# A change to a kernel

A Trainium2 kernel in raw Bass for eight cores. Each change is traced through the code before it is run; then its result is given, and at the end why.

## The inputs

From the reference program:

~~~python
kernel_name = 'mk_adaln_d1_jaxref_2048_691d61'
~~~

The reference program's inputs, by name, type and shape, before any split over the cores:

~~~text
L0_attn_x: float32 [4, 2048, 2048]
L0_attn_Wq: float32 [2048, 2048]
L0_attn_Wk: float32 [2048, 2048]
L0_attn_Wv: float32 [2048, 2048]
L0_attn_Wg: float32 [2048, 48]
L0_attn_Wo: float32 [2048, 2048]
L0_ffn_w_gating: float32 [2, 2048, 8192]
L0_ffn_w_linear: float32 [8192, 2048]
L0_c: float32 [4, 2048]
L0_wmod: float32 [2048, 12288]
~~~

## The kernel

This version passes the check below. Parts that the changes do not touch are left out, as marked.

~~~python
import numpy as np
import ml_dtypes
import concourse.bass as bass
import concourse.mybir as mybir
from concourse.bass_utils import run_bass_kernel_spmd
F32 = mybir.dt.float32
BF16 = mybir.dt.bfloat16
U8 = mybir.dt.uint8
ALU = mybir.AluOpType
AF = mybir.ActivationFunctionType
AX = mybir.AxisListType
BF = ml_dtypes.bfloat16
H, HD, D, NT, OT = 16, 128, 2048, 2048, 1024
NDC = 16
NHC = 64
KAPPA = float(HD) ** -0.5
INVIS = -2097152.0
THR_MIN = -1048576.0
CUR = 4194304.0
KEEP = 2.0 ** 127
EPS = 1e-5
def _cmp_row(b):
    return 32 * (b // 8) + 16 + b % 8
def _blocks(s):
    own = [2 * j + s for j in range(8)]
    oth = [2 * j for j in range(8)] if s == 1 else [15] + [2 * j - 1 for j in range(1, 8)]
    return own, oth
def _perm_ids(s):
    own, oth = _blocks(s)
    return np.concatenate([np.arange(b * 128, b * 128 + 128) for b in own + oth])
def _consts_for_parity(s):
    perm = _perm_ids(s)
# ... lines 33 to 37 left out
    c["cosk"] = np.tile(ck, (2, 1)).astype(BF)
# ... lines 39 to 56 left out
    Z = np.zeros((128, 128), np.float32)
# ... lines 58 to 60 left out
    c["tri"] = (KEEP * (tk <= tq).astype(np.float32)).astype(BF)
    return c
MOD_ORDER = [x for dc in range(16) for x in (16 + dc, dc)] + list(range(32, 96))
def _stage(ins):
    x = np.asarray(ins["L0_attn_x"], dtype=np.float32)
    def f32(n):
        return np.asarray(ins[n], np.float32)
    qkv = np.stack([f32("L0_attn_W" + n).reshape(16, 128, 16, 128) for n in "qkv"])
    wm = f32("L0_wmod").reshape(16, 128, 96, 128)[:, :, MOD_ORDER, :]
# ... lines 70 to 82 left out
    for core in range(8):
# ... lines 84 to 90 left out
        m["cT"] = np.ascontiguousarray(f32("L0_c")[b].reshape(16, 128).T)
        maps.append(m)
    return maps
def _slots():
    out = []
    for g in range(2):
        c0 = 4 * g
        for o in (0, 8):
            out.append((g, [(o + c0, 0, 512, 0)]))
        for o in (0, 8):
            out.append((g, [(o + c0 + 1, 128, 384, 0), (o + c0 + 3, 384, 128, 384)]))
        out.append((g, [(c0 + 2, 256, 256, 0), (8 + c0 + 2, 256, 256, 256)]))
        if g == 1:
            for o in (0, 8):
                for c in range(4):
                    out.append((g, [(o + c, 0, 512, 0)]))
    return out
SLOTS = _slots()
NSL = len(SLOTS)
LAST_OF_G = {max(i for i, s in enumerate(SLOTS) if s[0] == g): g for g in range(2)}
BAND = {5 * g + k: [(jl, a, 8 * a + jl) for jl, a in b]
        for g in range(2) for k, b in enumerate([[(0, 0)], [(0, 1)], [(1, 0), (3, 0)],
                                                 [(1, 1), (3, 1)], [(2, 0), (2, 1)]])}
BSEQ = {p: k for k, p in enumerate(sorted(BAND))}
TRI_SEQ = {p: k for k, p in enumerate(p for p in sorted(BAND) if BAND[p][0][1] == 0)}
PV_AT = {4: [("W", 0), ("W", 1), ("W", 2), ("W", 3)], 5: [("W", 4), ("D", 0), ("D", 1)],
         6: [("D", 2), ("D", 3)], 7: [("D", 4)],
         9: [("W", 5), ("W", 6)], 10: [("W", 7), ("W", 8), ("W", 9)],
         11: [("D", 5), ("D", 6)], 12: [("D", 7), ("D", 8)], 13: [("D", 9), ("D", 10)],
         14: [("D", 11), ("D", 12)], 15: [("D", 13)], 16: [("D", 14)], 17: [("D", 15)],
         18: [("D", 16)], 19: [("D", 17)]}
G_END = {0: 7, 1: 19}
PV_FIRST = {3: [("W", 0), ("W", 1)], 4: [("W", 2), ("W", 3)], 5: [("W", 4)],
            7: [("D", 0), ("D", 1)], 8: [("D", 2), ("D", 3), ("D", 4)],
            10: [("W", 5), ("W", 6)], 11: [("W", 7), ("W", 8), ("W", 9)],
            12: [("D", 5), ("D", 6)], 13: [("D", 7), ("D", 8)], 14: [("D", 9), ("D", 10)],
            15: [("D", 11), ("D", 12)], 16: [("D", 13), ("D", 14)], 17: [("D", 15)],
            18: [("D", 16)], 19: [("D", 17)]}
G_END_FIRST = {0: 8, 1: 19}
MASK_AT = {}
for _p in range(NSL):
    MASK_AT.setdefault((2, 3, 4, 4, 5, 6, 7, 8)[_p] if _p < 8 else _p, []).append(_p)
MASK_FIRST = {5: [0], 6: [1, 2], 7: [3, 4], 8: [5, 6, 7, 8]}
MASK_FIRST.update({p: [p] for p in range(9, NSL)})
NP, NM = 8, 8
N_MM = {"Q": 16, "K": 16, "V": 64}
COST = {"Q": 1.0, "K": 1.0, "V": 0.26}
LATE_V = [("V", H - 1, 1), ("V", H - 1, 3)]
LATE_SLOTS = 5
def _long_tiles(h):
    n = h + 1
    if n == H:
        return LATE_V
    qk = [("Q", n, 0), ("Q", n, 1), ("K", n, 0), ("K", n, 1), ("K", n, 2), ("K", n, 3)]
    if n == H - 1:
        return qk + [("V", n, 0), ("V", n, 2)]
    return qk + [("V", n, 0), ("V", n, 1), ("V", n, 2), ("V", n, 3)]
def _small_at(h):
    n = h + 1
    at = {1 if h < H - 1 else LATE_SLOTS + 1: [("VC", h, 0)], 11: [("OT", h, 0)]}
    if h < 12:
        at[3 if h else 8] = [("MG", h, 0)]
        at[9 if h else 12] = [("MG", h, 1)]
    if h == 0:
        at[3] = [("T", 0, 0), ("T", 0, 1)]
    if h >= 1:
        at[5] = [("OT", h - 1, 1)]
    if n < H:
        at[14] = [("SC", n, 0)]
        at[17] = [("T", n, 0), ("T", n, 1)]
    return at
MG_OF = [("MG", c * 24 // 64 // 2, c * 24 // 64 % 2) for c in range(64)]
MG_BLOCKS = {t: [c for c in range(64) if MG_OF[c] == t] for t in MG_OF}
def _pace(h):
    tiles = _long_tiles(h)
    slow = 2 if h == H - 2 else 1
    costs = [COST[t[0]] * (slow if t[0] == "V" else 1) for t in tiles for _ in range(N_MM[t[0]])]
    ends = [int(x) for x in np.cumsum([N_MM[t[0]] for t in tiles])]
    total = sum(costs)
    nsl = NSL if h < H - 1 else LATE_SLOTS
    counts, done_at, i, acc = [], {}, 0, 0.0
    for p in range(NSL):
        n0 = i
        while i < len(costs) and (acc < total * (p + 1) / nsl - 1e-6 or p >= nsl - 1):
            acc += costs[i]
            i += 1
        counts.append(i - n0)
        done_at[p] = [t for t, en in zip(tiles, ends) if n0 < en <= i]
    return counts, done_at
PACE = [_pace(h) for h in range(H)]
SMALL = [_small_at(h) for h in range(H)]
START_TILES = [("Q", 0, 0), ("Q", 0, 1), ("K", 0, 0), ("K", 0, 1), ("K", 0, 2), ("K", 0, 3),
               ("V", 0, 0), ("V", 0, 1), ("GT", 0, 0), ("V", 0, 2), ("V", 0, 3),
               ("SC", 0, 0)]
PE_ORDER = list(START_TILES)
for _h in range(H):
    for _p in range(NSL):
        PE_ORDER.append(("S", _h, _p))
        PE_ORDER += SMALL[_h].get(_p, [])
        PE_ORDER += PACE[_h][1][_p]
PE_ORDER.append(("OT", H - 1, 1))
F_TILES = [t for t in PE_ORDER if t[0] != "S"]
F_NO = {t: i for i, t in enumerate(F_TILES)}
ACT_KINDS = ("Q", "K", "V", "VC", "OT", "T", "GT", "SC")
DVE_KINDS = ("MG", "SC")
ACT_NO, DVE_NO = {}, {}
for _t in F_TILES:
    if _t[0] in ACT_KINDS:
        ACT_NO[_t] = len(ACT_NO) + 1
    if _t[0] in DVE_KINDS:
        DVE_NO[_t] = len(DVE_NO) + 1
START_BANK = {("K", 0, 0): 0, ("K", 0, 1): 1, ("K", 0, 2): 2, ("K", 0, 3): 3,
              ("Q", 0, 0): 4, ("Q", 0, 1): 5}
F_BANK, F_BEFORE = {}, {}
_kf, _ks, _held = 0, 0, {}
for _t in PE_ORDER:
    if _t in START_BANK:
        F_BANK[_t] = START_BANK[_t]
    elif _t[0] in ("Q", "K", "V"):
        F_BANK[_t] = 6 + _kf % 2
        _kf += 1
    else:
        F_BANK[_t] = 4 + _ks % 2
        _ks += 1
    F_BEFORE[_t] = _held.get(F_BANK[_t])
    _held[F_BANK[_t]] = _t
def _rope_pos(h):
    at = {}
    for p in range(NSL):
        for t in PACE[h][1][p]:
            if t[0] in "QK" and t[2] % 2 == 1:
                at.setdefault(min(p + 2, NSL - 1), []).append(
                    0 if t[0] == "Q" else 1 + t[2] // 2)
    return at
WO_EARLY, WO_FROM = 6, 12
WO_COUNT = [0 if p < WO_FROM else WO_EARLY * 16 * (p - WO_FROM + 1) // (NSL - WO_FROM)
            - WO_EARLY * 16 * (p - WO_FROM) // (NSL - WO_FROM) for p in range(NSL)]
_cum = [sum(WO_COUNT[:p + 1]) for p in range(NSL)]
WO_DONE = {p: [u for u in range(WO_EARLY) if (_cum[p - 1] if p else 0) < 16 * (u + 1) <= _cum[p]]
           for p in range(NSL)}
_ot = F_BANK[("OT", H - 1, 1)]
WO_BANK = [6 + u % 2 if u < 8 else (9 - _ot, _ot, 6, 7)[u % 4] for u in range(32)]
WO_PRIOR = [max([v for v in range(u) if WO_BANK[v] == WO_BANK[u]], default=None) for u in range(32)]
STAT_AT = {}
_v = 0
for _u in range(8, 32):
    STAT_AT[_u] = []
    for _ in range(2):
        if _v <= _u - 2:
            STAT_AT[_u].append(_v)
            _v += 1
STAT_AT[32] = list(range(_v, 32))
UP_ORDER = [(hc, hf) for hf in range(2) for hc in range(4)] + \
           [(hc, hf) for hc in range(4, NHC) for hf in range(2)]
UP_NO = {u: k for k, u in enumerate(UP_ORDER)}
MOD_SLOT = [i % 8 for i in range(32)] + [(0, 1, 8, 9)[i % 4] for i in range(64)]
MOD_AFTER = {3: 0, 6: 1, 9: 2, 12: 3, 15: 4}
MOD_VAL, MOD_PRIOR = [], []
_cnt, _lastin = {}, {}
for _i, _s in enumerate(MOD_SLOT):
    _cnt[_s] = _cnt.get(_s, 0) + 16
    MOD_VAL.append(_cnt[_s])
    MOD_PRIOR.append(_lastin.get(_s))
    _lastin[_s] = _i
def build_nc():
    nc = bass.Bass("TRN2", target_bir_lowering=False)
    def din(name, shape, dt=F32):
        return nc.dram_tensor(name, list(shape), dt, kind="ExternalInput").ap()
    xtok = din("xtok", (NT, D))
    xoT = din("xoT", (128, NDC, OT))
    wqkv = din("wqkv", (H, 128, 3, NDC, 128))
    wo = din("wo", (NDC, 128, NDC, 128))
    wg = din("wg", (128, NDC, 48))
    wu = din("wu", (NHC, 128, 2, NDC, 128))
    wl = din("wl", (NDC, 128, NHC, 128))
    wmod = din("wmod", (96, 128, NDC, 128))
    cT = din("cT", (128, 16))
    cos_c = din("cosk", (128, NT), BF16)
    sin_c = din("sink", (128, NT), BF16)
    ident_c = din("ident", (128, 128), BF16)
    am_c = din("ameans", (128, 256), BF16)
    cmpadd_c = din("cmpadd", (128, 256), BF16)
    curadd_c = din("curadd", (128, 256), BF16)
    swam_c = din("swam", (128, 1024), BF16)
    tri_c = din("tri", (128, 128), BF16)
    outT = nc.dram_tensor("outT", [D, OT], F32, kind="ExternalOutput").ap()
    x2_dr = nc.dram_tensor("x2_dr", [128, NDC, OT], F32, kind="Internal").ap()
    sem = nc.alloc_semaphore
    c0_ld, c1_ld, wg_ld = sem("c0_ld"), sem("c1_ld"), sem("wg_ld")
    x_ld = [sem(f"x_ld{i}") for i in range(4)]
    wm_ld = [sem(f"wm_ld{i}") for i in range(10)]
    w_ld = [[sem(f"w_ld{i}_{k}") for k in range(3)] for i in range(2)]
    sw_ld = [sem(f"sw_ld{i}") for i in range(2)]
    wo_ld = [sem(f"wo_ld{i}") for i in range(NDC)]
    xo_ld = [sem(f"xo_ld{i}") for i in range(NDC)]
    wu_ld = [sem(f"wu_ld{i}") for i in range(4)]
    wl_ld = [sem(f"wl_ld{i}") for i in range(8)]
    x2r_ld = [sem(f"x2r_ld{i}") for i in range(2)]
    out_st = [sem(f"out_st{i}") for i in range(2)]
    x2_st = sem("x2_st")
    silu_e, silu_rdy = sem("silu_e"), sem("silu_rdy")
    dve_ln, st_rdy, act_ln, rs_rdy, nm_rdy = (
        sem("dve_ln"), sem("st_rdy"), sem("act_ln"), sem("rs_rdy"), sem("nm_rdy"))
    xn_rdy, xt_full, xt_evA, xt_evV = sem("xn_rdy"), sem("xt_full"), sem("xt_evA"), sem("xt_evV")
    gm_done, mod_ev, hsc_rdy, gate_e, gate_rdy = (
        sem("gm_done"), sem("mod_ev"), sem("hsc_rdy"), sem("gate_e"), sem("gate_rdy"))
    init_rdy = sem("init_rdy")
    f_full, f_evA, f_evV = sem("f_full"), sem("f_evA"), sem("f_evV")
    s_full, p_rdy, p_used = sem("s_full"), sem("p_rdy"), sem("p_used")
    pw_rdy, pw_used, tri_k = sem("pw_rdy"), sem("pw_used"), sem("tri_k")
    m_rdy, pm_rdy = sem("m_rdy"), sem("pm_rdy")
    o_done, cmp_rdy, cmb, cmb_k = sem("o_done"), sem("cmp_rdy"), sem("cmb"), sem("cmb_k")
    rope_mul, rope_done, kc_rdy = sem("rope_mul"), sem("rope_done"), sem("kc_rdy")
    pc_rdy, rank_k, tin_rdy = sem("pc_rdy"), sem("rank_k"), sem("tin_rdy")
# ... lines 305 to 312 left out
    AMAX = 210688
    arena = nc.alloc_sbuf_tensor("ARENA", [128, AMAX], U8)
    PS = nc.alloc_psum_tensor("PS", [128, 8, 512], F32)
    def V_(off, shape, dt):
        per = int(np.prod(shape[1:])) * mybir.dt.size(dt)
        assert off % 32 == 0 and off + per <= AMAX, (off, per)
        ap = arena[0:shape[0], off:off + per].bitcast(dt)
        if len(shape) > 2:
            names = [f"d{i}" for i in range(1, len(shape))]
            ap = ap.rearrange("p (" + " ".join(names) + ") -> p " + " ".join(names),
                              **{n: shape[i + 1] for i, n in enumerate(names)})
        return ap
    A, B, C, DD = 0, 65536, 131072, 163840
    hT = V_(A, [128, NDC, NT], BF16)
# ... lines 327 to 363 left out
    PW = V_(SC0 + 10496, [128, 4, 2, 128], BF16)
    SM = SC0 + 12800
# ... lines 366 to 378 left out
    XN_OFF = [B + 12288, B + 16384, B + 20480, B + 57472]
    xn = [V_(o, [128, D], BF16) for o in XN_OFF]
    WM_OFF = [DD + 16384 + 4096 * i for i in range(4)] + [B + 45184, B + 28672, B + 49280, B + 53376]
    WM_OFF += [C + 12288, C + 28672]
    wm_sb = [V_(o, [128, NDC, 128], BF16) for o in WM_OFF]
    WO_OFF = [DD + 16384, DD + 20480, A, A + 4096] + [A + 4096 * dc for dc in range(4, NDC)]
# ... lines 385 to 398 left out
    WL_OFF = [DD + 8192 * i for i in range(4)] + [C + 8192 * i for i in range(4)]
    wl_sb = [V_(o, [128, 32, 128], BF16) for o in WL_OFF]
    x2r = V_(SC0, [128, 2, OT], F32)
    def act_at(hc):
        return act_lo[:, hc, :] if hc < 32 else act_hi[:, hc - 32, :]
    def bank(b):
        return PS[:, b, :]
    OALL = PS[:, 0:4, :]
    NF = len(F_TILES)
    def sync_program(e):
        e.dma_start(out=csb, in_=cT).then_inc(c0_ld, 16)
        e.dma_start(out=ident, in_=ident_c).then_inc(c0_ld, 16)
        def load_x(t):
            if t >= 4:
                e.wait_ge(xn_rdy, t - 3)
            e.dma_start(out=x_sb[:, t % 4, :], in_=xtok[t * 128:(t + 1) * 128, :]
                        ).then_inc(x_ld[t % 4], 16)
# ... lines 416 to 421 left out
        def load_xo(dc):
            e.dma_start(out=x2[:, dc, :], in_=xoT[:, dc, :]).then_inc(xo_ld[dc], 16)
        def swap(p):
            h, i = p // 3, p % 3
            second = ("Q", h, 1) if i == 0 else ("K", h, 2 * i - 1)
            e.wait_ge(f_evA, ACT_NO[second])
            if p >= 2:
                e.wait_ge(rope_done, p - 1)
            e.dma_start(out=swp[0:64, p % 2, :], in_=raw[64:128, p % 2, :]
                        ).then_inc(sw_ld[p % 2], 16)
            e.dma_start(out=swp[64:128, p % 2, :], in_=raw[0:64, p % 2, :]
                        ).then_inc(sw_ld[p % 2], 16)
# ... lines 434 to 441 left out
        for dc in range(3, 6):
            load_xo(dc)
        e.wait_ge(s_full, NSL * (H - 1))
        load_xo(6)
        e.wait_ge(s_full, NSL * H)
        load_xo(7)
        load_xo(8)
# ... lines 449 to 459 left out
        def load_x2r(dc):
            if dc >= 2:
                e.wait_ge(out_st[dc % 2], 16 * (dc // 2))
            e.dma_start(out=x2r[:, dc % 2, :], in_=x2_dr[:, dc, :]).then_inc(x2r_ld[dc % 2], 16)
# ... lines 464 to 472 left out
    def gpsimd_program(e):
        def load_mod(c):
            if c >= 36:
                e.wait_ge(f_full, F_NO[MG_OF[c - 36]] + 1)
            elif MOD_PRIOR[c] is not None:
                e.wait_ge(gm_done, MOD_PRIOR[c] + 1)
            e.dma_start(out=wm_sb[MOD_SLOT[c]], in_=wmod[c]).then_inc(wm_ld[MOD_SLOT[c]], 16)
        def load_qkv(h):
            for part in range(3):
                e.dma_start(out=wqkv_sb[:, h % 2, part], in_=wqkv[h, :, part]
                            ).then_inc(w_ld[h % 2][part], 16)
# ... lines 484 to 492 left out
        for h in range(H):
            for c in MG_BLOCKS.get(("MG", h, 0), ()):
                load_mod(32 + c)
            if h + 2 < H:
                e.wait_ge(f_full, F_NO[("V", h, 3)] + 1)
                load_qkv(h + 2)
            for c in MG_BLOCKS.get(("MG", h, 1), ()):
                load_mod(32 + c)
        def load_wo(dc):
            e.dma_start(out=wo_sb[dc], in_=wo[dc]).then_inc(wo_ld[dc], 16)
# ... lines 503 to 508 left out
        def load_up(hc):
            e.dma_start(out=wu_sb[:, hc % 4], in_=wu[hc]).then_inc(wu_ld[hc % 4], 16)
# ... lines 511 to 517 left out
        def load_down(u):
            dc, part = u // 2, u % 2
            e.dma_start(out=wl_sb[u % 8], in_=wl[dc, :, part * 32:(part + 1) * 32, :]
                        ).then_inc(wl_ld[u % 8], 16)
# ... lines 522 to 527 left out
        for u in range(4, 32):
            if u >= 8 and u % 2 == 0:
                e.wait_ge(wl_used, (u - 8) // 2 + 1)
            elif u >= 8:
                e.wait_ge(dn_ps, u - 7)
            load_down(u)
    def tensor_program(e):
        def bank_free(t):
            b = F_BEFORE[t]
            if b is not None and b[0] == "S":
                e.wait_ge(p_rdy, b[1] * NSL + b[2] + 1)
            if b in ACT_NO:
                e.wait_ge(f_evA, ACT_NO[b])
            if b in DVE_NO:
                e.wait_ge(f_evV, DVE_NO[b])
        def proj_tile(t):
            kind, n, i = t
            bank_free(t)
            part = 0 if kind == "Q" else 1
            e.wait_ge(w_ld[n % 2][part], 16 * (n // 2 + 1))
            for dc in range(NDC):
                mm = e.matmul(bank(F_BANK[t]), wqkv_sb[:, n % 2, part, dc, :],
                              hT[:, dc, i * 512:(i + 1) * 512],
                              start=(dc == 0), stop=(dc == NDC - 1))
                if dc == NDC - 1:
                    mm.then_inc(f_full, 1)
                yield mm
        def v_tile(t):
# ... lines 556 to 558 left out
            for k in range(4):
                c = 4 * i + k
                for dc in range(NDC):
                    mm = e.matmul(bank(F_BANK[t])[:, k * 128:(k + 1) * 128],
                                  hT[:, dc, c * 128:(c + 1) * 128],
                                  wqkv_sb[:, n % 2, 2, dc, :],
                                  start=(dc == 0), stop=(dc == NDC - 1))
                    if k == 3 and dc == NDC - 1:
                        mm.then_inc(f_full, 1)
                    yield mm
        def vc_tile(t):
            h = t[1]
            bank_free(t)
            e.wait_ge(f_evA, ACT_NO[("V", h, 3)])
            for c in range(16):
                mm = e.matmul(bank(F_BANK[t])[:, 0:128], am[:, 118 - _cmp_row(2 * c):246 - _cmp_row(2 * c)],
                              V_sb[:, h % 2, c, 0:128], start=(c == 0), stop=(c == 15))
                if c == 15:
                    mm.then_inc(f_full, 1)
                yield mm
        def ot_tile(t):
            _, h, g = t
            bank_free(t)
            for jl in range(4):
                e.wait_ge(cmb, 8 * h + 4 * g + jl + 1)
                mm = e.matmul(bank(F_BANK[t])[:, jl * 128:(jl + 1) * 128],
                              o_sb[:, g, jl, :], ident, start=True, stop=True)
                if jl == 3:
                    mm.then_inc(f_full, 1)
                yield mm
        def sc_tile(t):
            n = t[1]
            bank_free(t)
            e.wait_ge(kc_rdy, 2 * n + 2)
            for j in range(8):
                yield e.matmul(bank(F_BANK[t])[:, j * 32:(j + 1) * 32],
                               Q_sb[:, n % 2, j * 128:(j + 1) * 128], kcmp[:, n % 2, :],
                               start=(j == 0), stop=False)
            yield e.matmul(bank(F_BANK[t])[:, 0:256], ident, cmpadd,
                           start=False, stop=True).then_inc(f_full, 1)
        def t_tile(t):
            _, n, i = t
            bank_free(t)
            e.wait_ge(tin_rdy, 3 * n + 3)
            for k in range(4):
                mm = e.matmul(bank(F_BANK[t])[:, k * 128:(k + 1) * 128],
                              Tin[:, 4 * i + k, :], ident, start=True, stop=True)
                if k == 3:
                    mm.then_inc(f_full, 1)
                yield mm
        def mg_tile(t):
            bank_free(t)
            blocks = MG_BLOCKS[t]
            for k, c in enumerate(blocks):
                e.wait_ge(wm_ld[MOD_SLOT[32 + c]], MOD_VAL[32 + c])
                for dc in range(NDC):
                    mm = e.matmul(bank(F_BANK[t])[:, k:k + 1], wm_sb[MOD_SLOT[32 + c]][:, dc, :],
                                  silu[:, dc:dc + 1], start=(dc == 0), stop=(dc == NDC - 1))
                    if k == len(blocks) - 1 and dc == NDC - 1:
                        mm.then_inc(f_full, 1)
                    yield mm
        def wo_tile(u):
# ... lines 621 to 628 left out
            elif u == 8:
                e.wait_ge(p_rdy, NSL * H)
            else:
                e.wait_ge(f_evA, ACT_NO[("OT", H - 1, 1)])
# ... lines 633 to 640 left out
        TILE = {"Q": proj_tile, "K": proj_tile, "V": v_tile, "VC": vc_tile, "OT": ot_tile,
                "SC": sc_tile, "T": t_tile, "MG": mg_tile}
        def xt_tile(t):
            e.wait_ge(xn_rdy, t + 1)
            for i in range(4):
                b = 4 * t + i
                if b >= 6 and b % 2 == 0:
                    e.wait_ge(xt_evA, (b - 6) // 2 + 1)
                elif b >= 6:
# ... lines 650 to 656 left out
        def gemv(dc):
            if dc >= 2:
                e.wait_ge(mod_ev, 2 * (dc - 1))
            for a in range(2):
                c = 2 * dc + a
                e.wait_ge(wm_ld[MOD_SLOT[c]], MOD_VAL[c])
                for kc in range(NDC):
                    mm = e.matmul(bank(6 + dc % 2)[:, a:a + 1], wm_sb[MOD_SLOT[c]][:, kc, :],
                                  silu[:, kc:kc + 1], start=(kc == 0), stop=(kc == NDC - 1))
                mm.then_inc(gm_done, 1)
# ... lines 667 to 690 left out
        for t in START_TILES[6:]:
            if t[0] == "GT":
                bank_free(t)
                e.wait_ge(wg_ld, 16)
                for j in range(8):
                    for dc in range(NDC):
                        mm = e.matmul(bank(F_BANK[t])[:, j * 48:(j + 1) * 48],
                                      hT[:, dc, j * 128:(j + 1) * 128], wg_sb[:, dc, :],
                                      start=(dc == 0), stop=(dc == NDC - 1))
                mm.then_inc(f_full, 1)
            elif t[0] == "V":
                for _ in v_tile(t):
                    pass
            elif t[0] == "SC":
                e.wait_ge(c1_ld, 16 * 7)
                for _ in sc_tile(t):
                    pass
        def scores(h, p):
            g, segs = SLOTS[p]
            if p == 0:
                e.wait_ge(rope_done, 3 * h + 3)
            bank_free(("S", h, p))
            sb = bank(F_BANK[("S", h, p)])
            for n, (c, q0, wd, c0) in enumerate(segs):
                qs = slice(g * 512 + q0, g * 512 + q0 + wd)
                mm = e.matmul(sb[:, c0:c0 + wd], K_sb[:, h % 2, c * 128:(c + 1) * 128],
                              Q_sb[:, h % 2, qs], start=(n == 0), stop=(n == len(segs) - 1))
            mm.then_inc(s_full, 1)
        def pv_band(h, p):
            g = SLOTS[p][0]
            grp = 2 * h + g
            e.wait_ge(pw_rdy, 10 * h + BSEQ[p] + 1)
            if p == 0:
                e.wait_ge(f_evA, ACT_NO[("V", h, 3 if h < H - 1 else 2)])
                if h == 0:
                    e.wait_ge(init_rdy, 9)
            elif g == 1 and h == H - 1:
                e.wait_ge(f_evA, ACT_NO[("V", h, 3)])
            for jl, a, c in BAND[p]:
                if a == 0 and grp >= 1:
                    e.wait_ge(cmb, 4 * (grp - 1) + jl + 1)
                mm = e.matmul(bank(jl)[:, 129:258], PW[:, jl, a, :],
                              V_sb[:, h % 2, c + 4 * g, 0:129], start=(a == 0), stop=False)
            mm.then_inc(pw_used, 1)
        def pv(h, p):
            g, segs = SLOTS[p]
            gs = h * NSL + p
            e.wait_ge(pm_rdy, gs + 1)
            P = P_sb[gs % NP]
            for (c, q0, wd, c0) in segs:
                for k in range(wd // 128):
                    jl = q0 // 128 + k
                    mm = e.matmul(bank(jl)[:, 0:129], P[:, c0 + k * 128:c0 + (k + 1) * 128],
                                  V_sb[:, h % 2, c, 0:129], start=False, stop=False)
            mm.then_inc(p_used, 1)
            if p in LAST_OF_G:
                e.wait_ge(f_evA, ACT_NO[("VC", h, 0)])
                for jl in range(4):
                    e.matmul(bank(jl)[:, 258:386],
                             T_sb[:, h % 2, g * 512 + jl * 128:g * 512 + (jl + 1) * 128],
                             vcmp[:, h % 2, :], start=False, stop=True).then_inc(o_done, 1)
        def values(h, p):
            for kind, q in (PV_AT if h else PV_FIRST).get(p, ()):
                if kind == "W":
                    pv_band(h, q)
                else:
                    pv(h, q)
        def fillers(h):
            for t in _long_tiles(h):
                for mm in TILE[t[0]](t):
                    yield mm
            if h == H - 1:
                for u in range(WO_EARLY):
                    for mm in wo_tile(u):
                        yield mm
        for h in range(H):
            stream = fillers(h)
            for p in range(NSL):
                scores(h, p)
                if h >= 1:
                    values(h - 1, NSL + p)
                values(h, p)
                for t in SMALL[h].get(p, ()):
                    for _ in TILE[t[0]](t):
                        pass
                for _ in range(PACE[h][0][p] + (WO_COUNT[p] if h == H - 1 else 0)):
                    next(stream)
            for _ in stream:
                pass
        for p in range(NSL, NSL + 2):
            values(H - 1, p)
        for u in range(WO_EARLY, 8):
            for _ in wo_tile(u):
                pass
        for _ in ot_tile(("OT", H - 1, 1)):
            pass
        def stats(u):
            hf, dc = u // 16, u % 16
            e.wait_ge(x2b_rdy, u + 1)
            e.matmul(bank(hf), ones, x2b[:, u % 2, :], start=(dc == 0), stop=(dc == 15))
            e.wait_ge(sq_rdy, u + 1)
            e.matmul(bank(2 + hf), ones, sqr[:, u % 2, :], start=(dc == 0), stop=(dc == 15)
                     ).then_inc(sq_free, 1)
        for u in range(8, 32):
            for _ in wo_tile(u):
                pass
            for v in STAT_AT[u]:
                stats(v)
        for v in STAT_AT[32]:
            stats(v)
        for k, (hc, hf) in enumerate(UP_ORDER):
            e.wait_ge(wu_ld[hc % 4], 16 * (hc // 4 + 1))
            if k == 0:
                e.wait_ge(x2_rdy, 32)
                e.wait_ge(h2_rdy, 16)
            if k == 2:
                e.wait_ge(var_rdy, 2)
            if k == 4:
                e.wait_ge(h2_rdy, 32)
            if k >= 4:
                e.wait_ge(act_rdy, k - 3)
            for proj in range(2):
                for dc in range(NDC):
                    mm = e.matmul(bank(2 * ((k + 2) % 4) + proj), wu_sb[:, hc % 4, proj, dc, :],
                                  h2[:, hf, dc, :], start=(dc == 0), stop=(dc == NDC - 1))
            mm.then_inc(up_ps, 1)
        for u in range(32):
            dc, part = u // 2, u % 2
            e.wait_ge(wl_ld[u % 8], 16 * (u // 8 + 1))
            if u == 0:
                e.wait_ge(act_rdy, 125)
            if u == 1:
                e.wait_ge(act_rdy, 128)
            for hf in range(2):
                if part == 0 and dc >= 4:
                    e.wait_ge(res_rdy, 2 * (dc - 4) + hf + 1)
                for hl in range(32):
                    mm = e.matmul(bank((2 * dc + hf + 4) % 8), wl_sb[u % 8][:, hl, :],
                                  act_at(part * 32 + hl)[:, hf * 512:(hf + 1) * 512],
                                  start=(part == 0 and hl == 0), stop=(part == 1 and hl == 31))
                if part == 1:
                    mm.then_inc(dn_ps, 1)
                elif hf == 1:
                    mm.then_inc(wl_used, 1)
    def scalar_program(e):
        e.wait_ge(c0_ld, 32)
        e.activation(silu1, csb, AF.Exp, scale=-1.0).then_inc(silu_e, 1)
        def xt_out(t):
            for i in (0, 2):
                b = 4 * t + i
                e.wait_ge(xt_full, b + 1)
                e.activation(hT[:, 4 * i:4 * i + 4, t * 128:(t + 1) * 128],
                             bank(b % 6).rearrange("p (c n) -> p c n", c=4), AF.Copy
                             ).then_inc(xt_evA, 1)
        e.wait_ge(init_rdy, 9)
        for t in range(NDC):
            e.wait_ge(st_rdy, t + 1)
            e.activation(rstd1[:, t:t + 1], mv[:, t, 1:2], AF.Ln, bias=epsv).then_inc(act_ln, 1)
            e.wait_ge(act_ln, t + 1)
            e.activation(rstd1[:, t:t + 1], rstd1[:, t:t + 1], AF.Exp, scale=-0.5
                         ).then_inc(rs_rdy, 1)
            e.wait_ge(nm_rdy, t + 1)
            if t >= 4:
                e.wait_ge(xt_full, 4 * (t - 3))
            e.activation(xn[t % 4], x_sb[:, t % 4, :], AF.Identity, bias=nmr[:, t:t + 1],
                         scale=rstd1[:, t:t + 1]).then_inc(xn_rdy, 1)
            if t >= 1:
                xt_out(t - 1)
        xt_out(15)
        def drain(t):
            kind, n, i = t
            src = bank(F_BANK[t])
            e.wait_ge(f_full, F_NO[t] + 1)
            if kind == "VC":
                e.activation(vcmp[:, n % 2, :], src[:, 0:128], AF.Copy).then_inc(f_evA, 1)
            elif kind == "V":
                e.activation(V_sb[:, n % 2, 4 * i:4 * i + 4, 0:128],
                             src.rearrange("p (c d) -> p c d", c=4), AF.Copy).then_inc(f_evA, 1)
            elif kind in "QK":
                p = 3 * n + (0 if kind == "Q" else 1 + i // 2)
                if p >= 2:
                    e.wait_ge(rope_done, p - 1)
                e.activation(raw[:, p % 2, (i % 2) * 512:(i % 2 + 1) * 512], src, AF.Copy
                             ).then_inc(f_evA, 1)
            elif kind == "OT":
                e.activation(oT[:, i, n, :], src, AF.Copy).then_inc(f_evA, 1)
            elif kind == "SC":
                if n >= 1:
                    e.wait_ge(tin_rdy, 3 * n)
                e.activation(pc.rearrange("p a b -> p (a b)"), src[:, 0:256], AF.Exp,
                             scale=KAPPA / 64.0).then_inc(f_evA, 1)
            elif kind == "T":
                e.activation(T_sb[:, n % 2, i * 512:(i + 1) * 512], src, AF.Identity, scale=tsc
                             ).then_inc(f_evA, 1)
            elif kind == "GT":
                e.activation(gates.rearrange("p a b -> p (a b)"), src[:, 0:384], AF.Exp,
                             scale=-1.0).then_inc(f_evA, 1)
        def cmp_out(h, g):
            grp = 2 * h + g
            e.wait_ge(o_done, 4 * grp + 4)
            if grp >= 1:
                e.wait_ge(cmb, 4 * grp)
            e.activation(t_sb, OALL[:, :, 258:386], AF.Copy).then_inc(cmp_rdy, 1)
        for t in START_TILES:
            if t[0] in ACT_KINDS:
                drain(t)
        for h in range(H):
            for p in range(NSL):
                gs = h * NSL + p
                e.wait_ge(s_full, gs + 1)
                if gs >= NP:
                    e.wait_ge(p_used, gs - NP + 1)
                e.activation(P_sb[gs % NP], bank(F_BANK[("S", h, p)]), AF.Exp, scale=KAPPA
                             ).then_inc(p_rdy, 1)
                if p == G_END[1] - NSL and h >= 1:
                    cmp_out(h - 1, 1)
                if p == (G_END if h else G_END_FIRST)[0]:
                    cmp_out(h, 0)
                for t in SMALL[h].get(p, []) + PACE[h][1][p]:
                    if t[0] in ACT_KINDS:
                        drain(t)
        cmp_out(H - 1, 1)
        drain(("OT", H - 1, 1))
        def apply2(k):
            hf, dc = k // 16, k % 16
            e.wait_ge(t2_rdy, k + 1)
            e.activation(h2[:, hf, dc, :], t2[:, k % 2, :], AF.Identity,
                         bias=modv[:, 48 + dc:49 + dc], scale=onepc[:, 16 + dc:17 + dc]
                         ).then_inc(h2_rdy, 1)
        def rstd2(hf):
            e.wait_ge(var_rdy, hf + 1)
            e.activation(varr, varr, AF.Ln, bias=epsv).then_inc(ln2_a, 1)
            e.wait_ge(ln2_a, hf + 1)
            e.activation(rstdr, varr, AF.Exp, scale=-0.5).then_inc(rstd_rdy, 1)
        e.wait_ge(mod2_rdy, 3)
        e.wait_ge(cmb, 8 * H)
        for u in range(32):
            hf, dc = u // 16, u % 16
            e.wait_ge(x2_rdy, u + 1)
            if u >= 2:
                e.wait_ge(sq_free, u - 1)
            e.activation(x2b[:, u % 2, :], x2[:, dc, hf * 512:(hf + 1) * 512], AF.Copy
                         ).then_inc(x2b_rdy, 1)
            e.activation(sqr[:, u % 2, :], x2[:, dc, hf * 512:(hf + 1) * 512], AF.Square
                         ).then_inc(sq_rdy, 1)
            if u == 18:
                rstd2(0)
            if 19 <= u < 27:
                apply2(2 * (u - 19))
                apply2(2 * (u - 19) + 1)
        rstd2(1)
        for k in range(16, 32):
            apply2(k)
        for k in range(128):
            e.wait_ge(up_ps, k + 1)
            if k >= 2:
                e.wait_ge(act_rdy, k - 1)
            e.activation(gel[:, k % 2, :], bank(2 * ((k + 2) % 4)), AF.Gelu_apprx_tanh
                         ).then_inc(gel_rdy, 1)
    def vector_program(e):
        e.memset(epsv, EPS).then_inc(init_rdy, 1)
        e.memset(ones, 1.0).then_inc(init_rdy, 1)
        e.memset(V_sb[:, :, :, 128:130], 1.0).then_inc(init_rdy, 1)
        e.memset(Tin, 0.0).then_inc(init_rdy, 1)
        e.memset(tsc, 1.0).then_inc(init_rdy, 1)
        e.wait_ge(init_rdy, 5)
        for q in range(4):
            e.memset(tsc[32 * q:32 * q + 16], KEEP).then_inc(init_rdy, 1)
        lnk = 0
        e.wait_ge(silu_e, 1)
        e.tensor_scalar(silu1, silu1, 1.0, None, ALU.add).then_inc(dve_ln, 1)
        e.wait_ge(dve_ln, 1)
        e.reciprocal(silu1, silu1).then_inc(dve_ln, 1)
        e.wait_ge(dve_ln, 2)
        e.tensor_tensor(silu, silu1, csb, ALU.mult).then_inc(silu_rdy, 1)
        lnk = 2
        def stats1(t):
            nonlocal lnk
            e.wait_ge(x_ld[t % 4], 16 * (t // 4 + 1))
            for q in range(4):
                e.bn_stats(out=bnst[:, t % 4, q, :], in_=x_sb[:, t % 4, q * 512:(q + 1) * 512]
                           ).then_inc(dve_ln, 1)
                lnk += 1
            e.wait_ge(dve_ln, lnk)
            e.bn_aggr(out=mv[:, t, :], in_=bnst[:, t % 4]).then_inc(st_rdy, 1)
        def xt_out(t):
            for i in (1, 3):
                b = 4 * t + i
                e.wait_ge(xt_full, b + 1)
                e.tensor_copy(hT[:, 4 * i:4 * i + 4, t * 128:(t + 1) * 128],
                              bank(b % 6).rearrange("p (c n) -> p c n", c=4)
                              ).then_inc(xt_evV, 1)
        def mod_evac(dc):
            e.wait_ge(gm_done, 2 * dc + 2)
            e.tensor_scalar(onepc[:, dc:dc + 1], bank(6 + dc % 2)[:, 0:1], 1.0, None, ALU.add
                            ).then_inc(mod_ev, 1)
            e.tensor_copy(modv[:, dc:dc + 1], bank(6 + dc % 2)[:, 1:2]).then_inc(mod_ev, 1)
        stats1(0)
        for t in range(NDC):
# ... lines 990 to 1061 left out
        def drain(t):
            kind, n, i = t
            e.wait_ge(f_full, F_NO[t] + 1)
            if kind == "MG":
                blocks = MG_BLOCKS[t]
                e.tensor_copy(modv[:, 32 + blocks[0]:33 + blocks[-1]],
                              bank(F_BANK[t])[:, 0:len(blocks)]).then_inc(f_evV, 1)
            elif kind == "SC":
                top8(t)
        ck = 0
        def combine(h, g):
            nonlocal ck
            e.wait_ge(cmp_rdy, 2 * h + g + 1)
            e.reciprocal(rden, OALL[:, :, 128:258:129]).then_inc(cmb_k, 1)
            e.wait_ge(cmb_k, ck + 1)
            e.tensor_tensor(cof, rden, gates[:, 4 * g:4 * g + 4, 16 + h:33 + h:16], ALU.mult
                            ).then_inc(cmb_k, 1)
            e.wait_ge(cmb_k, ck + 2)
            if h >= 1:
                e.wait_ge(f_full, F_NO[("OT", h - 1, g)] + 1)
            for jl in range(4):
                e.scalar_tensor_tensor(t_sb[:, jl, :], bank(jl)[:, 0:128], cof[:, jl, 0:1],
                                       t_sb[:, jl, :], ALU.mult, ALU.add).then_inc(cmb_k, 1)
            for jl in range(4):
                e.wait_ge(cmb_k, ck + 3 + jl)
                e.scalar_tensor_tensor(o_sb[:, g, jl, :], bank(jl)[:, 129:257], cof[:, jl, 1:2],
                                       t_sb[:, jl, :], ALU.mult, ALU.add).then_inc(cmb, 1)
            ck += 6
# ... lines 1090 to 1114 left out
        def heads(P, p):
            k = p % 5
            if k < 2:
                return P[:, 0:128]
            return P.rearrange("p (s n) -> p s n", n=128)[:, 0:(3 if k == 4 else 4):(2 if k == 4 else 3), :]
        def twice(tab):
            return tab.unsqueeze(1).broadcast_to([128, 2, 128])
        def band(h, p):
            k, gs = p % 5, h * NSL + p
            P = P_sb[gs % NP]
            e.wait_ge(p_rdy, gs + 1)
            nb = 10 * h + BSEQ[p]
            if nb >= 5:
                e.wait_ge(pw_used, nb - 4)
            own, oth = swam[:, 1, 0:128], swam[:, 1, 128:256]
            if k == 0:
                e.tensor_tensor(PW[:, 0, 0, :], heads(P, p), own, ALU.min).then_inc(pw_rdy, 1)
                e.tensor_tensor(heads(P, p), heads(P, p), tri, ALU.min).then_inc(tri_k, 1)
            elif k == 1:
                e.tensor_tensor(PW[:, 0, 1, :], heads(P, p), swam[:, 0, 128:256] if p == 1 else oth,
                                ALU.min).then_inc(pw_rdy, 1)
            elif k == 2:
                e.tensor_tensor(PW[:, 1:4:2, 0, :], heads(P, p), twice(own), ALU.min
                                ).then_inc(pw_rdy, 1)
                e.tensor_tensor(heads(P, p), heads(P, p), twice(tri), ALU.min).then_inc(tri_k, 1)
            elif k == 3:
                e.tensor_tensor(PW[:, 1:4:2, 1, :], heads(P, p), twice(oth), ALU.min
                                ).then_inc(pw_rdy, 1)
            else:
                e.tensor_tensor(PW[:, 2, :, :], heads(P, p),
                                swam[:, 1, 0:256].rearrange("p (s n) -> p s n", s=2), ALU.min
                                ).then_inc(pw_rdy, 1)
                e.wait_ge(pw_rdy, nb + 1)
                e.tensor_tensor(P[:, 0:128], P[:, 0:128], tri, ALU.min).then_inc(tri_k, 1)
        m_count = 0
        m_of = {}
        def spread(h, p):
            nonlocal m_count
            g, segs = SLOTS[p]
            gs = h * NSL + p
            e.wait_ge(f_evA, ACT_NO[("T", h, g)])
            if gs >= NM:
                e.wait_ge(pm_rdy, gs - NM + 1)
            for (c, q0, wd, c0) in segs:
                q = g * 512 + q0
                e.stream_shuffle(M_32[:, gs % NM, c0 // 2:(c0 + wd) // 2],
                                 T_32[:, h % 2, q // 2:(q + wd) // 2], [c] * 32
                                 ).then_inc(m_rdy, 1)
                m_count += 1
            m_of[gs] = m_count
        def select(h, p):
            gs = h * NSL + p
            P = P_sb[gs % NP]
            e.wait_ge(m_rdy, m_of[gs])
            if p in TRI_SEQ:
                e.wait_ge(tri_k, 6 * h + TRI_SEQ[p] + 1)
            elif p in BAND:
                e.wait_ge(pw_rdy, 10 * h + BSEQ[p] + 1)
            else:
                e.wait_ge(p_rdy, gs + 1)
            e.tensor_tensor(P, P, M_sb[:, gs % NM, :], ALU.min).then_inc(pm_rdy, 1)
        def residual(u):
            hf, dc = u // 16, u % 16
            if hf == 0:
                e.wait_ge(xo_ld[dc], 16)
            e.wait_ge(wo_ps, u + 1)
            x2u = x2[:, dc, hf * 512:(hf + 1) * 512]
            e.scalar_tensor_tensor(x2u, bank(WO_BANK[u]), modv[:, 32 + dc:33 + dc], x2u,
                                   ALU.mult, ALU.add).then_inc(x2_rdy, 1)
        for h in range(H):
            ropes = _rope_pos(h)
            if h == H - 1:
                e.wait_ge(f_evV, DVE_NO[MG_OF[63]])
                clamp(32)
                clamp(80)
                e.tensor_scalar(onepc[:, 16:32], modv[:, 64:80], 1.0, None, ALU.add
                                ).then_inc(mod2_rdy, 1)
                e.wait_ge(mod2_rdy, 3)
            for p in range(NSL):
                gs = h * NSL + p
                if p in BAND:
                    band(h, p)
                at = MASK_AT if h else MASK_FIRST
                for q in at.get(p, ()):
                    select(h, q)
                for q in at.get(p + 1, ()):
                    spread(h, q)
                if p == G_END[1] - NSL and h >= 1:
                    combine(h - 1, 1)
                if p == (G_END if h else G_END_FIRST)[0]:
                    combine(h, 0)
                for t in SMALL[h].get(p, []) + PACE[h][1][p]:
                    if t[0] in DVE_KINDS:
                        drain(t)
                for i in ropes.get(p, ()):
                    rope(h + 1, i)
                if h == H - 1:
                    for u in WO_DONE[p]:
                        residual(u)
        combine(H - 1, 1)
        vk = 0
        def norm2(hf):
            nonlocal vk
            e.wait_ge(sq_free, 16 * hf + 16)
            if hf == 1:
                e.wait_ge(t2_rdy, 16)
            e.tensor_scalar(mrr, bank(hf), 1.0 / D, None, ALU.mult).then_inc(var_k, 1)
            e.wait_ge(var_k, vk + 1)
            e.tensor_tensor(rstdr, mrr, mrr, ALU.mult).then_inc(var_k, 1)
            e.wait_ge(var_k, vk + 2)
            vk += 2
            e.scalar_tensor_tensor(varr, bank(2 + hf), 1.0 / D, rstdr, ALU.mult, ALU.subtract
                                   ).then_inc(var_rdy, 1)
        def norm2b(hf):
            e.wait_ge(rstd_rdy, hf + 1)
            e.tensor_tensor(mrr, mrr, rstdr, ALU.mult).then_inc(mr_rdy, 1)
            e.wait_ge(mr_rdy, hf + 1)
        def apply2(k):
            hf, dc = k // 16, k % 16
            if k >= 2:
                e.wait_ge(h2_rdy, k - 1)
            e.tensor_tensor(t2[:, k % 2, :], x2[:, dc, hf * 512:(hf + 1) * 512], rstdr, ALU.mult
                            ).then_inc(t1_k, 1)
            e.wait_ge(t1_k, k + 1)
            e.tensor_tensor(t2[:, k % 2, :], t2[:, k % 2, :], mrr, ALU.subtract
                            ).then_inc(t2_rdy, 1)
        for u in range(WO_EARLY, 32):
            residual(u)
            if u == 17:
                e.wait_ge(x2_rdy, 16)
                norm2(0)
            if u == 18:
                norm2b(0)
            if 19 <= u < 27:
                apply2(2 * (u - 19))
                apply2(2 * (u - 19) + 1)
        e.wait_ge(x2_rdy, 32)
        norm2(1)
        norm2b(1)
        for k in range(16, 32):
            apply2(k)
        for k, (hc, hf) in enumerate(UP_ORDER):
            if hc == 32 and hf == 0:
                e.wait_ge(x2_st, 32 * 16)
            e.wait_ge(gel_rdy, k + 1)
            e.tensor_tensor(act_at(hc)[:, hf * 512:(hf + 1) * 512], gel[:, k % 2, :],
                            bank(2 * ((k + 2) % 4) + 1), ALU.mult).then_inc(act_rdy, 1)
        for dc in range(NDC):
            e.wait_ge(x2r_ld[dc % 2], 16 * (dc // 2 + 1))
            for hf in range(2):
                e.wait_ge(dn_ps, 2 * dc + hf + 1)
                e.scalar_tensor_tensor(x2r[:, dc % 2, hf * 512:(hf + 1) * 512],
                                       bank((2 * dc + hf + 4) % 8), modv[:, 80 + dc:81 + dc],
                                       x2r[:, dc % 2, hf * 512:(hf + 1) * 512],
                                       ALU.mult, ALU.add).then_inc(res_rdy, 1)
    with nc.Block() as blk:
        @blk.sync
        def _(eng):
            sync_program(eng)
        @blk.gpsimd
        def _(eng):
            gpsimd_program(eng)
        @blk.tensor
        def _(eng):
            tensor_program(eng)
        @blk.vector
        def _(eng):
            vector_program(eng)
        @blk.scalar
        def _(eng):
            scalar_program(eng)
    return nc
def kernel(**inputs):
    maps = _stage(inputs)
    nc = build_nc()
    res = run_bass_kernel_spmd(nc, maps, core_ids=list(range(8)))
    out = np.zeros((4, NT, D), np.float32)
    for core in range(8):
        b, s = core // 2, core % 2
        own = _perm_ids(s)[0:OT]
        oTv = np.asarray(res.results[core]["outT"])
        out[b, own] = oTv.T
    return out
~~~

## The check

Each version is built for the chip and then run in the instruction-level simulator with its race detector on. The run must end, and the outputs must be finite and agree with the reference within bounds. A version can fail by a data race, a semaphore race, a deadlock, NaN or inf, wrong values, a read of memory that it has not written, or a refusal by the build. The simulator fills memory that was never written with NaN and refuses most reads of bytes that still belong to an earlier tile.

## Change 1, to the kernel above

~~~diff
--- before.py
+++ after.py
@@ -179,6 +179,10 @@
     return counts, done_at
 PACE = [_pace(h) for h in range(H)]
 SMALL = [_small_at(h) for h in range(H)]
+def _tiles_at(h, p):
+    small = SMALL[h].get(p, [])
+    return ([t for t in small if t[0] == "T"] + PACE[h][1][p] +
+            [t for t in small if t[0] != "T"])
 START_TILES = [("Q", 0, 0), ("Q", 0, 1), ("K", 0, 0), ("K", 0, 1), ("K", 0, 2), ("K", 0, 3),
                ("V", 0, 0), ("V", 0, 1), ("GT", 0, 0), ("V", 0, 2), ("V", 0, 3),
                ("SC", 0, 0)]
@@ -186,8 +190,7 @@
 for _h in range(H):
     for _p in range(NSL):
         PE_ORDER.append(("S", _h, _p))
-        PE_ORDER += SMALL[_h].get(_p, [])
-        PE_ORDER += PACE[_h][1][_p]
+        PE_ORDER += _tiles_at(_h, _p)
 PE_ORDER.append(("OT", H - 1, 1))
 F_TILES = [t for t in PE_ORDER if t[0] != "S"]
 F_NO = {t: i for i, t in enumerate(F_TILES)}
@@ -215,13 +218,7 @@
     F_BEFORE[_t] = _held.get(F_BANK[_t])
     _held[F_BANK[_t]] = _t
 def _rope_pos(h):
-    at = {}
-    for p in range(NSL):
-        for t in PACE[h][1][p]:
-            if t[0] in "QK" and t[2] % 2 == 1:
-                at.setdefault(min(p + 2, NSL - 1), []).append(
-                    0 if t[0] == "Q" else 1 + t[2] // 2)
-    return at
+    return {7: [0], 10: [1], 13: [2]}
 WO_EARLY, WO_FROM = 6, 12
 WO_COUNT = [0 if p < WO_FROM else WO_EARLY * 16 * (p - WO_FROM + 1) // (NSL - WO_FROM)
             - WO_EARLY * 16 * (p - WO_FROM) // (NSL - WO_FROM) for p in range(NSL)]
@@ -770,11 +767,17 @@
                 if h >= 1:
                     values(h - 1, NSL + p)
                 values(h, p)
-                for t in SMALL[h].get(p, ()):
-                    for _ in TILE[t[0]](t):
-                        pass
+                small = SMALL[h].get(p, ())
+                for t in small:
+                    if t[0] == "T":
+                        for _ in t_tile(t):
+                            pass
                 for _ in range(PACE[h][0][p] + (WO_COUNT[p] if h == H - 1 else 0)):
                     next(stream)
+                for t in small:
+                    if t[0] != "T":
+                        for _ in TILE[t[0]](t):
+                            pass
             for _ in stream:
                 pass
         for p in range(NSL, NSL + 2):
@@ -906,7 +909,7 @@
                     cmp_out(h - 1, 1)
                 if p == (G_END if h else G_END_FIRST)[0]:
                     cmp_out(h, 0)
-                for t in SMALL[h].get(p, []) + PACE[h][1][p]:
+                for t in _tiles_at(h, p):
                     if t[0] in ACT_KINDS:
                         drain(t)
         cmp_out(H - 1, 1)
@@ -1203,7 +1206,7 @@
                     combine(h - 1, 1)
                 if p == (G_END if h else G_END_FIRST)[0]:
                     combine(h, 0)
-                for t in SMALL[h].get(p, []) + PACE[h][1][p]:
+                for t in _tiles_at(h, p):
                     if t[0] in DVE_KINDS:
                         drain(t)
                 for i in ropes.get(p, ()):
~~~

### Trace

1. Hunks in order.
 - Hunk 1 adds `_tiles_at(h, p)`: "T" tiles, then the long tiles finishing in the slot, then the other small tiles.
 - Hunk 2 builds `PE_ORDER` from it, so `F_NO`, `ACT_NO`, `DVE_NO`, `F_BANK` and `F_BEFORE` follow.
 - Hunk 3 replaces the computed `_rope_pos(h)` by `{7: [0], 10: [1], 13: [2]}`; it sets where vector calls `rope(h + 1, i)` (raw, swp, `sw_ld`, `rope_mul`, `rope_done`).
 - Hunk 4 reorders tensor issue: T, stream, remaining small tiles (banks 4 to 7, `f_full`).
 - Hunks 5 and 6 put `_tiles_at` into the scalar and vector drain loops (`f_evA`, `f_evV`).

2. Hunk 1: is any tile lost or doubled? `small` is split on `t[0] == "T"` and its negation, and `PACE[h][1][p]` appears once. All three parts are lists, so the concatenation is legal, and the function is defined after `PACE` and `SMALL`. The set is unchanged and only the order within a slot moves.

3. Hunks 2 and 4: does `f_full` still count completions in `F_NO` order? The slot count is NSL = 5 + 13 = 18. For an ordinary head the cost is 96 + 4·16.64 = 162.56, or 9.031 a slot. Cumulative stream matmuls after slots 0, 1, 2, 3 are 10, 19, 28, 37; after 5, 6, 8: 55, 64, 82; in slot 10 they pass 96. So Q0 ends in slot 1, Q1 in 3, K0 in 5, K1 in 6, K2 in 8, K3 in 10. In slot 1 the tensor queue issues Q0's last matmul (with its `f_full` increment), then VC; `_tiles_at` gives Q, VC. In slot 17 it gives both T tiles, then the stream. Matmuls start and complete in program order per the Trainium skill's TensorE page, so `F_NO[t] + 1` remains the right threshold.

4. Do the banks still alternate safely? Long tiles use `6 + _kf % 2`, while S and small tiles use `4 + _ks % 2`. The relative order inside the S/small class could change only if T and non-T tiles shared a slot. Head 0 slot 3 has only the two T tiles (its MG is at 8), and slot 17 has only T. Classes keep their own sequences, so the banks match the earlier assignment, and `F_BEFORE` names the same predecessors. `bank_free` uses the rebuilt `ACT_NO` and `DVE_NO`.

5. Hunks 5 and 6: do the drains follow the numbering? `ACT_NO` counts over `F_TILES`, which is built by `_tiles_at`; scalar loops over `_tiles_at` and increments `f_evA` once per ACT kind. SC is both an ACT and a DVE kind, and both loops see it in the same place. Vector's MG and SC order agrees with `DVE_NO` too. The counts stand.

6. Can the later small tiles form a cycle? VC in slot 1 waits for V(h,3), drained in the head before. For h = 15, `LATE_V` fits in 5 slots, so V(15,3) ends in slot 4 and VC stands in slot 6. SC in slot 14 waits `kc_rdy >= 2n + 2`, which the K ropes feed; the last rope is now at vector slot 13, ahead of slot 14. T in slot 17 waits `tin_rdy >= 3n + 3`, whose producer `top8` (body left out) is called in vector slot 14. No backward wait appears in these lines.

7. Hunk 3, heads 0 to 14: do the fixed slots suit the data? The removed code gave the second tile's slot plus 2: Q1 at 3 → 5, K1 at 6 → 8, K3 at 10 → 12. The new slots 7, 10, 13 are later. Scalar's drain of K2 (slot 8) has `p = 3n + 2` and waits `rope_done >= 3n + 1`, which means the Q rope at vector slot 7. Vector reaches the end of slot 7 needing scalar's slot 7 `cmp_out(h, 0)` for `combine` when h ≥ 1; scalar does that before slot 8. In head 0 `G_END_FIRST[0]` is 8, and scalar's slot 8 `cmp_out` needs D4, whose mask is selected in vector slot 7. K0 in slot 5 has `p = 3n + 1` and waits `rope_done >= 3n`, from the previous head. Head h+1 slot 0 `scores` waits `rope_done >= 3(h+1) + 3`, met at vector slot 13. Those heads go through.

8. Hunk 3, last head: what did the removed function return for h = 15? `_long_tiles(15)` returns `LATE_V`, two V tiles. The removed test `t[0] in "QK"` was never true there, so the result was `{}` and `rope(16, i)` was never called. The new return ignores `h`. In vector, `ropes = _rope_pos(h)` runs for every `h in range(H)`, and `for i in ropes.get(p, ()): rope(h + 1, i)` has no test on `h`. At h = 15, p = 7, vector therefore issues `rope(16, 0)`; at 10 and 13, `rope(16, 1)` and `rope(16, 2)`.

9. Is there any producer for head 16? `swap(p)` with p = 48 would look up `ACT_NO[("Q", 16, 1)]`; `F_TILES` ends at head 15, so that key does not exist, and building `swap(48)` would raise. The passing build shows no such swap was issued, and no hunk edits the sync program. Swaps therefore stop at p = 47. Each adds 2·16 = 32 to `sw_ld[p % 2]`; slot 0 gets p = 0, 2, …, 46, that is 24 swaps and a final 768. Rope number 48 needs swap 48's arrival, which by the same count is 32·25 = 800.

10. Does `rope` wait for its swap? Its body is left out. The swapped halves reach `swp` only by the DMA that increments `sw_ld`, and the ordering a kernel author has is the completion semaphore, as the DMA page of the Trainium skill says. A correct rope thus has to wait on a count per pair. With a count that grows by pair, the wait for pair 48 is never met. An internal guard on the head or a lookup of a missing key inside `rope` cannot be excluded from the printed lines; the earlier code had no reason for a guard.

11. What follows if vector blocks at h = 15, slot 7? `select(15, 7)` and later masks are not issued. Tensor's `pv` waits `pm_rdy >= gs + 1` for them and stops; scalar then stops on `p_used` or `s_full`. Vector never reaches `residual`, so no `x2_rdy` increments arrive and the output path starves. Nothing outside vector supplies the missing swap.

12. Weighing: the reorder is consistent across tensor, scalar and vector numbering. The fixed rope table drops the empty result for the last head and asks for three ropes of a head 16 that no engine projects, drains or swaps. The forecast is a hang of vector on `sw_ld` in head 15, slot 7, on every schedule. A missing-key refusal inside the unseen `rope` is the second possibility, and a guard inside it the only way to pass.

Verdict before the run: it deadlocks (chance of passing: 5 in 100).

### Result

The version deadlocked.

~~~text
DeadlockException: Deadlock detected!
simulate(): machine quiescent with 5 timeline(s) still parked — deadlock:
  Core 0: DVE is stuck at I-23939 (EventSemaphore, just before kernel.py:1018): sw_ld0 (Sem123) is 768 and must be >= 800. Everything found on this core that adds to it has run; SP I-272 (DMACopy, kernel.py:429) is the last in program order.
  Core 0: SP is stuck at I-283 (EventSemaphore, just before kernel.py:420): s_full (Sem194) is 281 and must be >= 288. PE I-12681 (Matmult, kernel.py:713) would add 1, but comes 10 instructions after I-12671, where PE is stuck; 6 more instructions would add to it.
  Core 0: PL is stuck at I-693 (EventSemaphore, just before kernel.py:507): f_full (Sem191) is 279 and must be >= 281. PE I-12700 (Matmult, kernel.py:581) would add 1, but comes 29 instructions after I-12671, where PE is stuck; 1 more instruction would add to it.
  Core 0: PE is stuck at I-12671 (EventSemaphore, just before kernel.py:729): pw_rdy (Sem197) is 158 and must be >= 159. DVE I-23946 (TensorTensor, kernel.py:1144) would add 1, but comes 7 instructions after I-23939, where DVE is stuck; 1 more instruction would add to it.
  Core 0: ACT is stuck at I-26330 (EventSemaphore, just before kernel.py:906): s_full (Sem194) is 281 and must be >= 282. PE I-12681 (Matmult, kernel.py:713) would add 1, but comes 10 instructions after I-12671, where PE is stuck; 6 more instructions would add to it.
~~~

## Trying a fix

Steps 8 and 9 found this fault: DVE, at `sw_ld0` 768 of 800, is in `rope(16, 0)`, for which SP has no swap left. PE's wait for `pw_rdy` 159 (have 158) is `band(15, 8)`, behind it. The repair must return no ropes for head 15.

~~~diff
--- before.py
+++ after.py
@@ -219,5 +219,5 @@
     _held[F_BANK[_t]] = _t
 def _rope_pos(h):
-    return {7: [0], 10: [1], 13: [2]}
+    return {7: [0], 10: [1], 13: [2]} if h < H - 1 else {}
 WO_EARLY, WO_FROM = 6, 12
 WO_COUNT = [0 if p < WO_FROM else WO_EARLY * 16 * (p - WO_FROM + 1) // (NSL - WO_FROM)
~~~

Head 15 gets an empty table again, so DVE goes on to `band(15, 8)` and the later masks. Heads 0 to 14 keep the fixed slots 7, 10 and 13, and already ran past them without a report. VC in slot 6 and OT in slot 11 of head 15 precede their users. The remaining risk is a fault in the tail, which the first run did not reach. Chance of passing: 93 in 100.

The patched version passed the check.

The run confirms that the deadlock is gone and that nothing else in the kernel fails the check; the patched version was not run on a chip. The patch cures the fault: three calls without a producer are no longer issued. It adds no wait and keeps the slots 7, 10 and 13 for heads 0 to 14 and the reordering. Its one edit was tested alone against the failing version.

## Why change 1 failed

The rule comes from the code: a wait whose increment no instruction issues never ends. Vector's loop calls `rope(h + 1, i)` for every head, so the table alone decides whether head 16 is asked for. In the first kernel `if t[0] in "QK"` protected the call: the long tiles of head 15 are only `LATE_V`, so its dictionary was empty. A chip would hang too (not run).

The trace in hindsight. The forecast was right. Steps 8 and 9 decided it, and both numbers of step 9 match the message.

Step 11 is false where it says "Tensor's `pv` waits `pm_rdy >= gs + 1` for them and stops". Tensor stops in `pv_band`, within slot 10. `PV_AT[10]` holds only W entries, so the next `pv` call, D 5 in slot 11, is not reached.

Step 10 rested on the left-out body of `rope`. The message settles its doubt: there is a count per pair, and no guard on the head kept vector from waiting for it. Of step 11's "`p_used` or `s_full`", the message shows `s_full`. The patched version keeps the reordering, and it passes in the simulator.

To carry over. When a computed schedule is replaced by a fixed table in a kernel that works one head ahead, check the last head: the old computation may have been empty there, and each call the table adds needs a producer for its semaphore count.
